# A change to a kernel

A Trainium2 kernel in raw Bass. Each change is traced through the code before it is run; then its result is given, and at the end why.

## The inputs

From the reference program:

~~~python
kernel_name = 'mk_xattn_ffn_d1_seqx_r8_2e5a33'
~~~

The reference program's inputs, by name, type and shape:

~~~text
x: float32 [32, 128, 128]
ctx_1024: float32 [32, 128, 128]
_lenS2: int32 [32]
L0_xattn_Wq: float32 [128, 128]
L0_xattn_Wk: float32 [128, 128]
L0_xattn_Wv: float32 [128, 128]
L0_xattn_Wo: float32 [128, 128]
L0_ffn_centroids: float32 [8, 128]
L0_ffn_gamma: float32 [8, 128]
L0_ffn_beta: float32 [8, 128]
L0_ffn_W1: float32 [8, 512, 128]
L0_ffn_b1: float32 [8, 512]
L0_ffn_W2: float32 [8, 128, 512]
L0_ffn_b2: float32 [8, 128]
~~~

## The kernel

This version passes the check below. Parts that the changes do not touch are left out, as marked.

~~~python
import struct
from contextlib import ExitStack
import concourse.bass as bass
from concourse import mybir
F32 = mybir.dt.float32
BF16 = mybir.dt.bfloat16
I32 = mybir.dt.int32
ALU = mybir.AluOpType
ACT = mybir.ActivationFunctionType
AX = mybir.AxisListType
def xattn_ffn_kernel(nc, x_dram, ctx_dram, lens_dram, wq_dram, wk_dram, wv_dram, wo_dram,
                     cent_dram, gamma_dram, beta_dram, w1_dram, b1_dram, w2_dram, b2_dram, out_dram):
    B, S, D = x_dram.shape
    P = 128
    H, DH = 16, D // 16
    CB = 4
    NCH = B // CB
    TOK = CB * S
    SG = 4
    SLOTS = CB * (H // SG)
    NPAIR = H // 2
    NT = 6
    HROWS = NT * DH
    SROWS = 2 * HROWS
    MROWS = SROWS + 3
    VW = 32
    QSCALE = float(DH) ** -0.5
    EPS = 1e-5
    ONE_ONE = struct.unpack("<f", struct.pack("<I", 0x3F803F80))[0]
    E, F, _ = w1_dram.shape
    FC = F // P
    T = B * S
    ROOM = T + P
    UN = 8
    NTILE = -(-(T // P + E - 1) // UN) * UN
    PW = 2 * D + 4
    GATE, TOKEN = 2 * D, 2 * D + 1
    NOWHERE = 1 << 20
    XT, QQ, CT, KK, VV, FT = 0, 1, 4, 6, 9, 12
    E_FIRST = 2
    PREPARE = (1, 3, 5, 8, 10, 12)
    SIDES = (range(FC // 2), range(FC // 2, FC))
    XN_AT = {6: (0, 1), 8: (2,), 10: (3,)}
    Z_AT = {12: (0,), 14: (1, 2), 15: (3,)}
    NPL = 7
    POS = SLOTS
    STEPS = NCH + 4
    assert S == P and D == P and DH == 8
    es = ExitStack()
    with es:
        def sb(name, shape, dt=F32):
            return es.enter_context(nc.sbuf_tensor(name, shape, dt))
        def psum(name, shape, dt=F32):
            return es.enter_context(nc.psum_tensor(name, shape, dt))
        def sem(name):
            return es.enter_context(nc.semaphore(name))
        q_scr = nc.dram_tensor("q_scr", (P, NT, TOK), BF16, kind="Internal").ap()
        k_scr = nc.dram_tensor("k_scr", (P, NT, TOK), BF16, kind="Internal").ap()
        m_scr = nc.dram_tensor("m_scr", (96, S), BF16, kind="Internal").ap()
        routed = nc.dram_tensor("routed", (E * ROOM + P, PW), F32, kind="Internal").ap()
        x_all = sb("x_all", [P, B, D])
# ... lines 62 to 67 left out
        q_parts = sb("q_parts", [P, 3, TOK], BF16)
        k_parts = sb("k_parts", [P, 3, TOK], BF16)
# ... lines 70 to 94 left out
        neg_half = sb("neg_half", [P, B])
# ... lines 96 to 113 left out
        centT = sb("centT", [P, E])
        f_stats = sb("f_stats", [P, CB, 6])
        f_mv = sb("f_mv", [P, CB, 2])
        f_neg_mean = sb("f_neg_mean", [P, CB])
        f_bias = sb("f_bias", [P, CB])
        f_vare = sb("f_vare", [P, CB])
        f_rstd = sb("f_rstd", [P, CB])
        f_rz = sb("f_rz", [P, CB])
        p_tmp = sb("p_tmp", [P, CB])
        eps_t = sb("eps_t", [P, CB])
        feats = sb("feats", [P, CB, D])
        featsT = sb("featsT", [P, TOK])
        rows = [sb(f"rows{i}", [P, CB, PW]) for i in range(2)]
# ... lines 127 to 133 left out
        before = sb("before", [P, E], BF16)
# ... lines 135 to 153 left out
        tile_expert = sb("tile_expert", [P, NTILE], I32)
# ... lines 155 to 171 left out
        names = ("weights_in ident_done x_in x_first lens_in ctx_in_s wt_done wt_copied const_done mask_done "
# ... lines 173 to 176 left out
                 "wo_done x1_done out_done0 out_done1 out_done2 out_done3 stack_init0 stack_init1 ones_init v_init pool_turn sp_turn "
                 "vec_in b2_in w_in0 w_in1 w_in2 w_in3 w1t_done w2t_done w1raw_ready w2T_ready beta_done w1T_ready b1_ready "
                 "route_init stat_step stats_ready route_vars pl_step feats_ready z_ready residual_ready best_ready choice_step here_ready before_ready rank_read fT_done fT_ready score_done "
                 "gate_exp place_step place_ready onehot_ready rank_done row_ready score_read vec_turn token_next scattered vec_turned vecT_ready "
                 "count_done table_step pad_ready padded0 padded1 table_ready tile_in0 tile_in1 tile_in2 tile_in3 tile_in4 tile_in5 tile_in6 tile_in7 "
                 "zt_done zT_ready up_done0 up_done1 w1_here w2_here hidT_ready0 hidT_ready1 down_done ysum_ready y_ready").split()
        s = {n: sem(n) for n in names}
        block = es.enter_context(nc.Block())
        CREDIT = 2
        PV_CREDIT = 4
        def load_expert(engine, e):
            engine.dma_start(w1_stage[e % 4][:, :, :], w1_dram[e].rearrange("(c f) d -> f c d", f=P)).then_inc(s[f"w_in{e % 4}"], 16)
            engine.dma_start(w2_stage[e % 4][:, :], w2_dram[e]).then_inc(s[f"w_in{e % 4}"], 16)
        def pad(engine, i):
            engine.wait_ge(s["pad_ready"], 1)
            for e in range(i * E // 2, (i + 1) * E // 2):
                row = engine.value_load(pad_place[0:1, e:e + 1], min_val=0, max_val=E * ROOM - P)
                engine.dma_start(routed[bass.ds(row, P), :], empty[:, :]).then_inc(s[f"padded{i}"], 16)
        @block.sync
        def _(sp):
            sp.dma_start(x_all[:, 0:CB, :], x_dram[0:CB].rearrange("b t d -> t b d")).then_inc(s["x_first"], 16)
            sp.dma_start(lens_i[:, :], lens_dram.rearrange("(o b) -> o b", o=1).broadcast_to([P, B])).then_inc(s["lens_in"], 16)
            sp.dma_start(x_all[:, CB:2 * CB, :], x_dram[CB:2 * CB].rearrange("b t d -> t b d")).then_inc(s["x_first"], 16)
            for i, w in enumerate((wq_dram, wk_dram, wv_dram, wo_dram)):
                sp.dma_start(w_raw[:, i, :], w).then_inc(s["weights_in"], 16)
            def load_ctx(c):
                src = ctx_dram[bass.ds(CB * c, CB)]
                sp.dma_start(ctx_in[:, :, :], src.rearrange("b t d -> t b d")).then_inc(s["ctx_in_s"], 16)
                sp.dma_start(ctx_first[:, :, :], src[:, 0:1, :].rearrange("b o d -> o b d").broadcast_to([P, CB, D])).then_inc(s["ctx_in_s"], 16)
            load_ctx(0)
            with nc.allow_non_contiguous_dma(reason="8 x 128 values"):
# ... lines 208 to 211 left out
            for c in range(2, NCH, 2):
                sp.dma_start(x_all[:, CB * c:CB * (c + 2), :], x_dram[CB * c:CB * (c + 2)].rearrange("b t d -> t b d")).then_inc(s["x_in"], 16)
            for e in range(E_FIRST):
                load_expert(sp, e)
            def load_stack(r, half, columns):
                q_rows = q_scr.rearrange("(s i d) c t -> i (d c) s t", i=2, d=DH)
                for i in range(2):
                    sp.dma_start(q_stack[r][HROWS * i:HROWS * (i + 1), :, i, columns], q_rows[i][:, :, columns]).then_inc(s["stack_in"], 16)
                sp.dma_start(k_stack[r][0:SROWS, :, columns], k_scr.rearrange("(s i) c t -> (i c) s t", i=16)[:, :, columns]).then_inc(s["stack_in"], 16)
            def step(t, r):
                k = 2 * t + r
                known = isinstance(t, int)
                if not known or 1 <= k <= NCH:
                    if not known or k >= 3:
                        sp.wait_ge(s["st_done"], SLOTS * (k - 2))
                    sp.wait_ge(s["stack_in"], 96 * (k - 1) + 48)
                    sp.sem_inc(s["sp_turn"])
                    load_stack((r + 1) % 2, 1, slice(TOK // 2, TOK))
                if not known or k < NCH - 1:
                    sp.wait_ge(s["cT_done"], k + 1)
                    sp.sem_inc(s["sp_turn"])
                    load_ctx(k + 1)
                if not known or k < NCH:
                    if not (known and k == 0):
                        sp.wait_ge(s["stack_in"], 96 * k)
                    for ready, scr, (lo, hi), parts, (first, end) in (("q_hi", q_scr, (0, 3), q_parts, (0, 1)),
                                                                     ("q_mid", q_scr, (3, 5), q_parts, (1, 2)),
                                                                     ("q_lo", q_scr, (5, 6), q_parts, (2, 3)),
                                                                     ("k_hi", k_scr, (5, 6), k_parts, (0, 1)),
                                                                     ("k_mid", k_scr, (3, 5), k_parts, (0, 2)),
                                                                     ("k_lo", k_scr, (0, 3), k_parts, (0, 3))):
                        sp.wait_ge(s[ready], k + 1)
                        part = parts[:, first:end, :]
                        if hi - lo > end - first:
                            part = part.broadcast_to([P, hi - lo, TOK])
                        sp.dma_start(scr[:, lo:hi, :], part).then_inc(s["scr_written"], 16)
                    sp.wait_ge(s["scr_written"], 96 * (k + 1))
                    if not known or k >= 2:
                        sp.wait_ge(s["st_done"], SLOTS * (k - 2) + SLOTS // 2)
                    if known and k < 2:
                        sp.wait_ge(s[f"stack_init{r}"], 1)
                    sp.sem_inc(s["sp_turn"])
                    load_stack(r, 0, slice(0, TOK // 2))
            step(0, 0)
            for e in range(E_FIRST, 4):
                load_expert(sp, e)
            sp.dma_start(b2_row[:, :, :], b2_dram.rearrange("(o e) d -> o e d", o=1).broadcast_to([P, E, D])).then_inc(s["b2_in"], 16)
            step(0, 1)
            step(1, 0)
# ... lines 261 to 267 left out
            pad(sp, 0)
            sp.wait_ge(s["scattered"], 16 * (B + 1))
            for i in range(2):
                sp.wait_ge(s[f"padded{i}"], 16 * E // 2)
            sp.wait_ge(s["table_ready"], 1)
            def load_tile(t, q):
                i = UN * t + q
                if not (isinstance(t, int) and t == 0):
                    sp.wait_ge(s["y_ready"], i - UN + 1)
                    sp.sem_inc(s["sp_turn"])
                    sp.wait_ge(s[f"out_done{q % 4}"], 16 * (2 * t + q // 4 - 1))
                    sp.sem_inc(s["sp_turn"])
                row = sp.value_load(tile_row[0:1, bass.ds(i, 1)], min_val=0, max_val=E * ROOM)
                sp.dma_start(tile_in[q], routed[bass.ds(row, P), :]).then_inc(s[f"tile_in{q}"], 16)
# ... lines 282 to 289 left out
        def _(pool):
            def stack_constants(i):
                pool.memset(q_stack[i][:, :, :, :].rearrange("p a b t -> p (a b t)").bitcast(F32), 0.0).then_inc(s[f"stack_init{i}"], 1)
            def deviations(i, bs):
                pool.wait_ge(s["vare_ready"], i + 1)
                pool.tensor_tensor(rstd[:, bs], x_vare[:, bs], neg_half[:, bs], ALU.pow).then_inc(s["ln_pow"], 1)
# ... lines 296 to 308 left out
            def constants():
                pool.memset(v_blk[1][:, :, :, :], 0.0).then_inc(s["v_init"], 1)
                stack_constants(1)
                deviations(1, slice(2 * CB, B))
                pool.memset(empty[:, :], 0.0).then_inc(s["pool_turn"], 1)
                pool.memset(eps_t[:, :], EPS)
                pool.memset(ones16[:, :], 1.0)
                pool.memset(ones_e[:, :], 1.0)
                pool.memset(before[:, :], 0.0)
                for i in range(2):
                    pool.memset(rows[i][:, :, TOKEN + 1:PW], 0.0)
                pool.memset(upto[:, :], 1.0).then_inc(s["route_init"], 1)
                pool.wait_ge(s["route_init"], 1)
                pool.memset(empty[:, TOKEN:TOKEN + 1].bitcast(I32), NOWHERE).then_inc(s["route_init"], 1)
                pool.affine_select(out=upto[:, :], in_=upto[:, :], compare_op=ALU.is_gt, fill=0.0, base=0,
                                   pattern=[[1, P]], channel_multiplier=-1)
                pool.iota(expert_id[:, :], pattern=[[1, E]], base=0, channel_multiplier=0, allow_small_or_imprecise_dtypes=True)
                pool.iota(expert_base[:, :], pattern=[[ROOM, E]], base=0, channel_multiplier=0, allow_small_or_imprecise_dtypes=True)
                pool.iota(tile_bound[:, :], pattern=[[P, T // P]], base=0, channel_multiplier=0, allow_small_or_imprecise_dtypes=True)
                pool.iota(tile_id[:, :], pattern=[[1, NTILE]], base=0, channel_multiplier=0, allow_small_or_imprecise_dtypes=True)
                pool.iota(token_f[:, :], pattern=[[S, CB]], base=0, channel_multiplier=1,
                          allow_small_or_imprecise_dtypes=True).then_inc(s["route_init"], 1)
                pool.wait_ge(s["route_init"], 3)
                pool.dma_start(routed[E * ROOM:E * ROOM + P, :], empty[:, :]).then_inc(s["scattered"], 16)
            def route_vars(c):
                steps = ((f_rstd, f_vare[:, :], neg_half[:, 0:CB], ALU.pow), (p_tmp, f_rstd[:, :], f_rstd[:, :], ALU.mult),
                         (p_tmp, p_tmp[:, :], f_mv[:, :, 1], ALU.mult), (p_tmp, p_tmp[:, :], eps_t[:, :], ALU.add),
                         (p_tmp, p_tmp[:, :], neg_half[:, 0:CB], ALU.pow), (f_rz, p_tmp[:, :], f_rstd[:, :], ALU.mult),
                         (f_bias, f_rz[:, :], f_neg_mean[:, :], ALU.mult))
                pool.wait_ge(s["route_vars"], c + 1)
                if not (isinstance(c, int) and c == 0):
                    pool.wait_ge(s["z_ready"], CB * c)
                for i, (out, a, b, op) in enumerate(steps):
                    if i:
                        pool.wait_ge(s["pl_step"], NPL * c + i)
                    pool.tensor_tensor(out[:, :], a, b, op).then_inc(s["pl_step"], 1)
                assert NPL == len(steps)
            def residual(c, buf):
                if not (isinstance(c, int) and c == 0):
                    pool.wait_ge(s["scattered"], 16 + 16 * CB * (c - 1))
                pool.wait_ge(s["feats_ready"], c + 1)
                pool.tensor_tensor(rows[buf][:, :, D:2 * D], feats[:, :, :], x_all[:, bass.ds(CB * c, CB), :], ALU.add).then_inc(s["residual_ready"], 1)
            def scatter(c, buf):
                pool.wait_ge(s["residual_ready"], c + 1)
                pool.wait_ge(s["z_ready"], CB * (c + 1))
                pool.wait_ge(s["place_ready"], c + 1)
                pool.sem_inc(s["pool_turn"])
                for b in range(CB):
                    pool.indirect_dma_start(out=routed, out_offset=bass.IndirectOffsetOnAxis(ap=place[buf][:, b:b + 1], axis=0),
                                            in_=rows[buf][:, b, :], in_offset=None).then_inc(s["scattered"], 16)
            def low_part(k, parts, rest, ready, lo):
                pool.wait_ge(s[ready], k + 1)
                pool.tensor_tensor(parts[:, 2, :], rest[:, :], parts[:, 1, :], ALU.subtract).then_inc(s[lo], 1)
            def keep_columns(c, buf):
                if isinstance(c, int) and c == 0:
                    pool.wait_ge(s["v_init"], 2)
                if not (isinstance(c, int) and c < 2):
                    pool.wait_ge(s["pv_done"], PV_CREDIT + SLOTS * (c - 1))
                pool.sem_inc(s["pool_turn"])
                pool.tensor_copy(v_blk[buf][:, :, :, DH:2 * DH],
                                 keep[:, bass.ds(CB * c, CB)].unsqueeze(2).unsqueeze(3).broadcast_to([P, CB, H, DH])).then_inc(s["keep_cols"], 1)
            def step(t, r):
                k = 2 * t + r
                known = isinstance(t, int)
                if not known or k < NCH:
                    low_part(k, q_parts, q_rest, "q_mid", "q_lo")
                if not known or 1 <= k <= NCH:
                    keep_columns(k - 1, (r + 1) % 2)
                if not known or k < NCH:
                    low_part(k, k_parts, k_rest, "k_mid", "k_lo")
                if not known or 3 <= k < NCH + 3:
                    route_vars(k - 3)
                    residual(k - 3, (r + 1) % 2)
                if not known or 4 <= k < NCH + 4:
                    scatter(k - 4, r)
            step(0, 0)
            constants()
# ... lines 386 to 393 left out
            def store(t, q):
                pool.wait_ge(s["y_ready"], UN * t + q + 1)
                pool.sem_inc(s["pool_turn"])
                pool.indirect_dma_start(out=out_rows, out_offset=bass.IndirectOffsetOnAxis(ap=tile_in[q][:, TOKEN:TOKEN + 1].bitcast(I32), axis=0),
                                        in_=y_out[q % 4], in_offset=None, bounds_check=T - 1, oob_is_err=False).then_inc(s[f"out_done{q % 4}"], 16)
            with pool.Fori(0, NTILE // UN) as t:
                for q in range(UN):
                    store(t, q)
        @block.scalar
        def _(act):
# ... lines 404 to 407 left out
            def expert_weights(e):
                r = e % 2
                act.wait_ge(s["w1t_done"], e + 1)
                if e >= 2:
                    act.wait_ge(s["beta_done"], e - 1)
                    act.wait_ge(s["w1T_ready"], e - 1)
                act.activation(w1_rawT[r][:, :], st_bank[:, r].rearrange("p a b -> p (a b)"), ACT.Copy).then_inc(s["w1raw_ready"], 1)
                act.wait_ge(s["w2t_done"], e + 1)
                act.activation(w2T[:, e, :], pv_bank[:, r, :], ACT.Copy).then_inc(s["w2T_ready"], 1)
                if E_FIRST <= e and e + 2 < E:
                    load_expert(act, e + 2)
            def normalise(c, batches):
                act.wait_ge(s["ln_done"], (1 if isinstance(c, int) and c < 2 else 2))
                for b in batches:
                    act.activation(xn[:, b, :], x_all[:, bass.ds(CB * c + b, 1), :].rearrange("p o d -> p (o d)"), ACT.Identity,
                                   bias=x_bias[:, bass.ds(CB * c + b, 1)], scale=rstd[:, bass.ds(CB * c + b, 1)]).then_inc(s["xn_ready"], 1)
            def outputs_out(c, b):
                act.wait_ge(s["pv_done"], PV_CREDIT + SLOTS * c + 4 * b + 4)
                act.wait_ge(s["oq_done"], CB * c + b + 1)
                act.activation(oT_raw[:, b % 2, :], pv_bank[:, b % 2, :], ACT.Copy).then_inc(s["otraw_ready"], 1)
            def normed_out(c, b):
                act.wait_ge(s["onT_done"], 1 + CB * c + b + 1)
                act.activation(oT_norm[:, :], misc[:, 0:S], ACT.Copy).then_inc(s["onT_ready"], 1)
            def max_out(c, half):
                act.wait_ge(s["mt_done"], 2 * c + half + 1)
                if not (isinstance(c, int) and c == 0 and half == 0):
                    act.wait_ge(s["m_in"], 16 * (2 * c + half))
                act.activation(mT[:, :], mT_ps, ACT.Copy).then_inc(s["mT_ready"], 1)
                act.wait_ge(s["mT_ready"], 2 * c + half + 1)
                act.dma_start(m_scr, mT[:, :]).then_inc(s["m_written"], 16)
            def max_rows(c, half, buf):
                act.wait_ge(s["m_written"], 16 * (2 * c + half + 1))
                act.dma_start(q_stack[buf][SROWS:MROWS, :, :, 2 * S * half:2 * S * (half + 1)].rearrange("p s i t -> p (s i) t"),
                              m_scr.rearrange("(p h b) t -> p h (b t)", p=3, b=2)).then_inc(s["m_in"], 16)
            def step(t, r):
# ... lines 443 to 448 left out
                for pos in range(POS):
# ... lines 450 to 476 left out
                    if proj and pos == kk:
                        act.wait_ge(s["k_done"], k + 1)
                        act.activation(k_parts[:, 0, :], keys_bank[:, :], ACT.Copy).then_inc(s["k_hi"], 1)
                    if proj and pos == kk + 2:
                        act.wait_ge(s["k_rest_r"], k + 1)
                        act.activation(k_parts[:, 1, :], k_rest[:, :], ACT.Copy).then_inc(s["k_mid"], 1)
                    if st and pos in (5, 9, 13):
                        outputs_out(k - 2, (pos - 5) // 4)
# ... lines 485 to 498 left out
                    if pick and pos == 3:
                        act.wait_ge(s["best_ready"], k - 3)
                        act.activation(gate_e[:, :, :], best[:, :, :], ACT.Exp, scale=-1.0).then_inc(s["gate_exp"], 1)
                    if tail and pos == FT:
                        act.wait_ge(s["fT_done"], k - 2)
                        act.activation(featsT[:, :], pj_bank[:, :], ACT.Copy).then_inc(s["fT_ready"], 1)
                    if tail and pos in Z_AT:
                        act.wait_ge(s["pl_step"], NPL * (k - 2))
                        if not (known and k == 3):
                            act.wait_ge(s["scattered"], 16 + 16 * CB * (k - 4))
                        for b in Z_AT[pos]:
                            act.activation(rows[(r + 1) % 2][:, b, 0:D], x_all[:, bass.ds(CB * (k - 3) + b, 1), :].rearrange("p o d -> p (o d)"),
                                           ACT.Identity, bias=f_bias[:, b:b + 1], scale=f_rz[:, b:b + 1]).then_inc(s["z_ready"], 1)
                    if more and pos in XN_AT and not (known and k == 1):
                        act.wait_ge(s["xT_done"], k + 1)
                        normalise(k + 1, XN_AT[pos])
# ... lines 515 to 520 left out
            step(0, 0)
            act.wait_ge(s["vec_turned"], 1)
            act.activation(centT[:, :], pj_bank[:, 0:E], ACT.Copy)
            act.activation(b1T[:, :], pj_bank[:, 64:64 + E * FC], ACT.Copy).then_inc(s["vecT_ready"], 1)
            for e in range(E_FIRST):
                expert_weights(e)
# ... lines 527 to 533 left out
            for k in range(NCH - 2, STEPS):
                step(k // 2, k % 2)
            def fetch_w1(t, q):
                i = UN * t + q
                e = act.value_load(tile_expert[0:1, bass.ds(i, 1)], min_val=0, max_val=E - 1)
                if not (isinstance(t, int) and i < 2):
                    act.wait_ge(s["up_done1"], i - 1)
                act.activation(w1_now[q % 2][:, :], w1T[:, bass.ds(e, 1), :].rearrange("p o n -> p (o n)"), ACT.Copy).then_inc(s["w1_here"], 1)
            def turned_z(t, q):
                i = UN * t + q
                act.wait_ge(s["zt_done"], i + 1)
                if not (isinstance(t, int) and i < 4):
                    act.wait_ge(s["up_done1"], i - 3)
                act.activation(zT[q % 4], (misc, pj_bank)[q % 2][:, 0:P], ACT.Copy).then_inc(s["zT_ready"], 1)
            def hidden(t, q):
                i = UN * t + q
                e = act.value_load(tile_expert[0:1, bass.ds(i, 1)], min_val=0, max_val=E - 1)
                act.wait_ge(s["up_done1"], i + 1)
                if not (isinstance(t, int) and i < 2):
                    act.wait_ge(s["down_done"], i - 1)
                for c in SIDES[1]:
                    last = act.activation(hidT[q % 2][:, P * c:P * (c + 1)], st_bank[:, q % 2, c, :], ACT.Relu,
                                          bias=b1T[:, bass.ds(FC * e + c, 1)])
                last.then_inc(s["hidT_ready1"], 1)
            pad(act, 1)
            act.wait_ge(s["table_ready"], 1)
            fetch_w1(0, 0)
            turned_z(0, 0)
            turned_z(0, 1)
            def tiles_of(t, last):
                for q in range(UN):
                    if not (last and q == UN - 1):
                        fetch_w1(t if q < UN - 1 else t + 1, (q + 1) % UN)
                    hidden(t, q)
                    if not (last and q >= UN - 2):
                        turned_z(t if q < UN - 2 else t + 1, (q + 2) % UN)
            tiles_of(0, False)
# ... lines 571 to 574 left out
        def _(dve):
            dve.sem_inc(s["max_done"], CREDIT)
            dve.sem_inc(s["x1_done"], 1)
            def ones_rows(i):
                dve.memset(k_stack[i][SROWS:MROWS, :, :].rearrange("p s t -> p (s t)").bitcast(F32), ONE_ONE).then_inc(s["ones_init"], 1)
# ... lines 580 to 583 left out
            dve.wait_ge(s["mchunk"], 1)
            dve.tensor_scalar(nonempty[:, :], lens_f[:, :], 0.0, None, ALU.is_gt).then_inc(s["mchunk"], 1)
            dve.tensor_scalar(masked_f[:, :], lens_f[:, :], key_id[:, 0:1], None, ALU.is_le).then_inc(s["mchunk"], 1)
            dve.wait_ge(s["mchunk"], 3)
            dve.tensor_tensor(tmp_a[:, :], masked_f[:, :], nonempty[:, :], ALU.mult).then_inc(s["mchunk"], 1)
            dve.wait_ge(s["mchunk"], 4)
            dve.tensor_copy(masked_i[:, :], tmp_a[:, :]).then_inc(s["mchunk"], 1)
            dve.tensor_scalar(keep[:, :], tmp_a[:, :], -1.0, 1.0, ALU.mult, ALU.add).then_inc(s["mask_done"], 1)
            def x_stats(i, lo, hi):
                if i == 0:
                    dve.wait_ge(s["x_first"], 32)
# ... lines 595 to 618 left out
            def x_scales(i, lo, hi):
                dve.wait_ge(s["ln_pow"], i + 1)
                dve.tensor_tensor(rstd[:, lo:hi], rstd[:, lo:hi], nonempty[:, lo:hi], ALU.mult).then_inc(s["rstd_ready"], 1)
                dve.wait_ge(s["rstd_ready"], i + 1)
                dve.tensor_tensor(x_bias[:, lo:hi], x_neg_mean[:, lo:hi], rstd[:, lo:hi], ALU.mult).then_inc(s["ln_done"], 1)
            def mask_ctx(c):
                dve.tensor_copy(mask_chunk[:, :], masked_i[:, bass.ds(CB * c, CB)]).then_inc(s["mchunk"], 1)
                dve.wait_ge(s["mchunk"], 6 + c)
                dve.wait_ge(s["ctx_in_s"], 32 * (c + 1))
                dve.copy_predicated(ctx_in[:, :, :], mask_chunk[:, :].unsqueeze(2).broadcast_to([P, CB, D]), ctx_first[:, :, :]).then_inc(s["ctx_ready"], 1)
# ... lines 629 to 645 left out
            def expert_weights(e):
                r = e % 2
                dve.wait_ge(s["w1raw_ready"], e + 1)
                dve.tensor_scalar(w1T[:, e, :], w1_rawT[r][:, :], gammaT[:, e:e + 1], None, ALU.mult).then_inc(s["w1T_ready"], 1)
            def hidden_bias(e):
                r = e % 2
                dve.wait_ge(s["beta_done"], e + 1)
                br = b1T[:, FC * e:FC * (e + 1)]
                dve.tensor_tensor(br, st_bank[:, r, 0, 0:FC], br, ALU.add).then_inc(s["b1_ready"], 1)
            def row_stats(c, batches):
                dve.wait_ge(s["x1_done"], 1 + CB * c + batches[-1] + 1)
                for b in batches:
                    dve.bn_stats(f_stats[:, b, :], x_all[:, bass.ds(CB * c + b, 1), :]).then_inc(s["stat_step"], 1)
            def moments(c):
                if not (isinstance(c, int) and c == 0):
                    dve.wait_ge(s["pl_step"], NPL * c)
                dve.wait_ge(s["stat_step"], CB * (c + 1))
                dve.sem_inc(s["vec_turn"])
                for b in range(CB):
                    last = dve.bn_aggr(f_mv[:, b, :], f_stats[:, b, :])
                last.then_inc(s["stats_ready"], 1)
                dve.wait_ge(s["stats_ready"], c + 1)
                dve.tensor_scalar(f_neg_mean[:, :], f_mv[:, :, 0], -1.0, None, ALU.mult)
                dve.tensor_scalar(f_vare[:, :], f_mv[:, :, 1], EPS, None, ALU.add).then_inc(s["route_vars"], 1)
            def normalise_rows(c):
                dve.wait_ge(s["pl_step"], NPL * c + 1)
                if not (isinstance(c, int) and c == 0):
                    dve.wait_ge(s["residual_ready"], c)
                    dve.wait_ge(s["fT_done"], c)
                for b in range(CB):
                    last = dve.tensor_scalar(feats[:, b, :], x_all[:, bass.ds(CB * c + b, 1), :].rearrange("p o d -> p (o d)"),
                                             f_mv[:, b, 0:1], f_rstd[:, b:b + 1], ALU.subtract, ALU.mult)
                last.then_inc(s["feats_ready"], 1)
            wide = [P, CB, E]
            every_expert = expert_id[:, :].unsqueeze(1).broadcast_to(wide)
            def choose(c, part):
                n = 3 * c
                if part == 0:
                    dve.wait_ge(s["score_done"], c + 1)
                    dve.tensor_copy(score[:, :, :], score_ps.rearrange("p (b e) -> p b e", e=E)).then_inc(s["score_read"], 1)
                    dve.wait_ge(s["score_read"], c + 1)
                    dve.tensor_reduce(best[:, :, 0], score[:, :, :], AX.X, ALU.max).then_inc(s["best_ready"], 1)
                if part == 1:
                    dve.wait_ge(s["best_ready"], c + 1)
                    dve.tensor_tensor(cand[:, :, :], score[:, :, :], best[:, :, :].broadcast_to(wide), ALU.is_lt).then_inc(s["choice_step"], 1)
                if part == 2:
                    dve.wait_ge(s["choice_step"], n + 1)
                    dve.scalar_tensor_tensor(out=cand[:, :, :], in0=cand[:, :, :], scalar=float(E), in1=every_expert,
                                             op0=ALU.mult, op1=ALU.add).then_inc(s["choice_step"], 1)
                if part == 3:
                    dve.wait_ge(s["choice_step"], n + 2)
                    dve.tensor_reduce(choice[:, :, 0], cand[:, :, :], AX.X, ALU.min).then_inc(s["choice_step"], 1)
                if part == 4:
                    dve.wait_ge(s["choice_step"], n + 3)
                    dve.tensor_tensor(onehot[:, :, :], choice[:, :, :].broadcast_to(wide), every_expert, ALU.is_equal).then_inc(s["onehot_ready"], 1)
            def placing(c, buf, part):
                if part == 0:
                    dve.wait_ge(s["onehot_ready"], c + 1)
                    with nc.allow_low_precision(reason="counts up to 32"):
                        dve.tensor_reduce(here[:, :], onehot[:, :, :].rearrange("p b e -> p e b"), AX.X, ALU.add).then_inc(s["here_ready"], 1)
# ... lines 706 to 709 left out
                    dve.tensor_scalar(gate_e[:, :, :], gate_e[:, :, :], 1.0, None, ALU.add).then_inc(s["place_step"], 1)
                if part == 1:
                    dve.wait_ge(s["rank_read"], c + 1)
                    dve.tensor_tensor(place_f[:, :, :], place_f[:, :, :], onehot[:, :, :], ALU.mult).then_inc(s["place_step"], 1)
# ... lines 714 to 720 left out
                    dve.tensor_copy(rows[buf][:, :, TOKEN].bitcast(I32), token_f[:, :]).then_inc(s["row_ready"], 1)
                    with nc.allow_low_precision(reason="whole numbers below 2**24, one of them not zero"):
                        dve.tensor_reduce(place[buf][:, :], place_f[:, :, :], AX.X, ALU.add).then_inc(s["place_ready"], 1)
                    dve.wait_ge(s["row_ready"], c + 1)
                    dve.tensor_scalar(token_f[:, :], token_f[:, :], float(TOK), None, ALU.add).then_inc(s["token_next"], 1)
                    dve.wait_ge(s["token_next"], c + 1)
            def weigh(c, b):
                oq = misc[:, :].rearrange("q (h w) -> q h w", w=VW)
                n = CB * c + b
                dve.wait_ge(s["oq_done"], CREDIT + n + 1)
                dve.reciprocal(z_inv[:, :, :], oq[:, :, DH:DH + 1]).then_inc(s["zinv_ready"], 1)
                dve.wait_ge(s["zinv_ready"], n + 1)
                dve.wait_ge(s["onT_done"], 1 + n)
                dve.tensor_tensor(o_norm[:, :, :], oq[:, :, 0:DH], z_inv[:, :, :].broadcast_to([P, H, DH]), ALU.mult).then_inc(s["on_ready"], 1)
            def add_to_x(c, b):
                dve.wait_ge(s["wo_done"], CB * c + b + 1)
                xr = x_all[:, bass.ds(CB * c + b, 1), :].rearrange("p o d -> p (o d)")
                dve.tensor_tensor(xr, misc[:, S:2 * S], xr, ALU.add).then_inc(s["x1_done"], 1)
# ... lines 739 to 816 left out
            def link(ins):
                n[0] += 1
                ins.then_inc(s["table_step"], 1)
                dve.wait_ge(s["table_step"], n[0])
            dve.wait_ge(s["count_done"], 1)
            link(dve.tensor_copy(count[:, :], pj_bank[:, 0:E]))
            dve.tensor_tensor(pad_place[:, :], count[:, :], expert_base[:, :], ALU.add).then_inc(s["pad_ready"], 1)
# ... lines 824 to 834 left out
            dve.tensor_scalar(tile_expert[:, :], tile_e[:, :, 0], float(E - 1), None, ALU.min)
            dve.tensor_scalar(tile_row[:, :], tile_b[:, :, 0], float(P), float(E * ROOM), ALU.mult, ALU.min).then_inc(s["table_ready"], 1)
            dve.wait_ge(s["table_ready"], 1)
            dve.wait_ge(s["b2_in"], 16)
            def expert_of(i):
                return dve.value_load(tile_expert[0:1, bass.ds(i, 1)], min_val=0, max_val=E - 1)
            def fetch_w2(t, q, e):
                i = UN * t + q
                if not (isinstance(t, int) and i < 2):
                    dve.wait_ge(s["down_done"], i - 1)
                dve.tensor_copy(w2_now[q % 2][:, :], w2T[:, bass.ds(e, 1), :].rearrange("p o n -> p (o n)")).then_inc(s["w2_here"], 1)
            def hidden(t, q, e):
                i = UN * t + q
                dve.wait_ge(s["up_done0"], i + 1)
                if not (isinstance(t, int) and i < 2):
                    dve.wait_ge(s["down_done"], i - 1)
                for c in SIDES[0]:
                    last = dve.tensor_scalar(hidT[q % 2][:, P * c:P * (c + 1)], s_bank[:, q % 2, c, :],
                                             b1T[:, bass.ds(FC * e + c, 1)], 0.0, ALU.add, ALU.max)
                last.then_inc(s["hidT_ready0"], 1)
            def finish(t, q, e):
                i = UN * t + q
                dve.wait_ge(s["down_done"], i + 1)
                dve.tensor_tensor(y_sum[q % 2], pv_bank[:, q % 2, 0:D], b2_row[:, bass.ds(e, 1), :].rearrange("p o n -> p (o n)"),
                                  ALU.add).then_inc(s["ysum_ready"], 1)
                if not (isinstance(t, int) and i < 4):
                    dve.wait_ge(s[f"out_done{q % 4}"], 16 * (2 * t + q // 4))
                dve.wait_ge(s["ysum_ready"], i + 1)
                dve.scalar_tensor_tensor(out=y_out[q % 4], in0=y_sum[q % 2], scalar=tile_in[q][:, GATE:GATE + 1],
                                         in1=tile_in[q][:, D:2 * D], op0=ALU.mult, op1=ALU.add).then_inc(s["y_ready"], 1)
            def tiles_of(t, first):
                e_last = None if first else expert_of(UN * t - 1)
                e = expert_of(UN * t)
                for q in range(UN):
                    hidden(t, q, e)
                    fetch_w2(t, q, e)
                    e_next = expert_of(UN * t + q + 1) if q < UN - 1 else None
                    if not (first and q == 0):
                        finish(t if q else t - 1, (q - 1) % UN, e_last)
                    e_last, e = e, e_next
            tiles_of(0, True)
            with dve.Fori(1, NTILE // UN) as t:
                tiles_of(t, False)
            finish(NTILE // UN - 1, UN - 1, expert_of(NTILE - 1))
        @block.tensor
        def _(pe):
            pe.sem_inc(s["pv_done"], PV_CREDIT)
# ... lines 882 to 889 left out
            def expert_weights(e):
                r = e % 2
                pe.wait_ge(s[f"w_in{e % 4}"], 32 * (e // 4 + 1))
                if e >= 2:
                    pe.wait_ge(s["b1_ready"], e - 1)
                    pe.wait_ge(s["w2T_ready"], e - 1)
                for c in range(FC):
                    last = pe.transpose(st_bank[:, r, c, :], w1_stage[e % 4][:, c, :], ident[:, :])
                last.then_inc(s["w1t_done"], 1)
                for c in range(FC):
                    last = pe.transpose(pv_bank[:, r, P * c:P * (c + 1)], w2_stage[e % 4][:, P * c:P * (c + 1)], ident[:, :])
                last.then_inc(s["w2t_done"], 1)
            def beta_part(e):
                pe.wait_ge(s["w1raw_ready"], e + 1)
                for c in range(FC):
                    last = pe.matmul(st_bank[:, e % 2, 0, c:c + 1], w1_rawT[e % 2][:, P * c:P * (c + 1)], betaT[:, e:e + 1], start=True, stop=True)
                last.then_inc(s["beta_done"], 1)
            def queries_first(c, b):
                n = CB * c + b
                pe.wait_ge(s["otraw_ready"], CREDIT + n + 1)
                pe.wait_ge(s["x1_done"], 1 + n)
                for g in range(4):
                    last = pe.transpose(misc[:, S * g:S * (g + 1)], oT_raw[:, b % 2, S * g:S * (g + 1)], ident[:, :])
                last.then_inc(s["oq_done"], 1)
            def heads_first(c, b):
                pe.wait_ge(s["on_ready"], CB * c + b + 1)
                pe.transpose(misc[:, 0:S], o_norm[:, :, :].rearrange("q h d -> q (h d)"), ident[:, :]).then_inc(s["onT_done"], 1)
            def through_wo(c, b):
                pe.wait_ge(s["onT_ready"], CB * c + b + 1)
                pe.matmul(misc[:, S:2 * S], oT_norm[:, :], wT[:, 3, :], start=True, stop=True).then_inc(s["wo_done"], 1)
            def turn_max(c, half):
                pe.wait_ge(s["mp_ready"], 2 * c + half + 1)
                if not (isinstance(c, int) and c == 0 and half == 0):
                    pe.wait_ge(s["mT_ready"], 2 * c + half)
                pe.transpose(mT_ps, m_parts[:, :, :, :].rearrange("q p h b -> q (p h b)"), ident16[:, :]).then_inc(s["mt_done"], 1)
            def weighed(c, b, g, buf):
                n = SG * b + g
                if n == 0:
                    pe.wait_ge(s["v_ready"], CB * (c + 1))
                    pe.wait_ge(s["keep_cols"], c + 1)
                if g == 0:
                    pe.wait_ge(s["otraw_ready"], CB * c + b + 1)
                pe.wait_ge(s["exp_done"], CREDIT + SLOTS * c + n + 1)
                for j in range(SG):
                    last = pe.matmul(pv_bank[32 * j:32 * (j + 1), b % 2, S * g:S * (g + 1)], v_blk[buf][:, b, SG * g + j, :],
                                     e_ring[:, n % 4, j, :], start=True, stop=True)
                last.then_inc(s["pv_done"], 1)
# ... lines 937 to 1078 left out
            def turn_z(t, q):
                pe.wait_ge(s[f"tile_in{q}"], 16 * (t + 1))
                pe.transpose((misc, pj_bank)[q % 2][:, 0:P], tile_in[q][:, 0:D], ident[:, :]).then_inc(s["zt_done"], 1)
            def up(t, q):
                i = UN * t + q
                pe.wait_ge(s["zT_ready"], i + 1)
                pe.wait_ge(s["w1_here"], i + 1)
                for side in range(2):
                    if not (isinstance(t, int) and i < 2):
                        pe.wait_ge(s[f"hidT_ready{side}"], i - 1)
                    for c in SIDES[side]:
                        last = pe.matmul((s_bank, st_bank)[side][:, q % 2, c, :], w1_now[q % 2][:, P * c:P * (c + 1)], zT[q % 4], start=True, stop=True)
                    last.then_inc(s[f"up_done{side}"], 1)
            def down(t, q):
                i = UN * t + q
                pe.wait_ge(s["w2_here"], i + 1)
                pe.wait_ge(s["hidT_ready0"], i + 1)
                pe.wait_ge(s["hidT_ready1"], i + 1)
                if not (isinstance(t, int) and i < 2):
                    pe.wait_ge(s["ysum_ready"], i - 1)
                for c in range(FC):
                    last = pe.matmul(pv_bank[:, q % 2, 0:D], hidT[q % 2][:, P * c:P * (c + 1)], w2_now[q % 2][:, D * c:D * (c + 1)],
                                     start=(c == 0), stop=(c == FC - 1))
                last.then_inc(s["down_done"], 1)
            def tiles_of(t, first, last):
                for q in range(UN):
                    up(t, q)
                    if not (first and q == 0):
                        down(t if q else t - 1, (q - 1) % UN)
                    if not (last and q >= UN - 2):
                        turn_z(t if q < UN - 2 else t + 1, (q + 2) % UN)
# ... lines 1110 to 1117 left out
_INS = ['x', 'ctx_1024', '_lenS2', 'L0_xattn_Wq', 'L0_xattn_Wk', 'L0_xattn_Wv', 'L0_xattn_Wo', 'L0_ffn_centroids',
        'L0_ffn_gamma', 'L0_ffn_beta', 'L0_ffn_W1', 'L0_ffn_b1', 'L0_ffn_W2', 'L0_ffn_b2']
_OUT = (32, 128, 128)
def kernel(**inputs):
# ... lines 1122 to 1127 left out
    for name in _INS:
        a = _np.ascontiguousarray(inputs[name])
        arrays[f"in_{name}_dram"] = a
        args.append(nc.dram_tensor(f"in_{name}_dram", a.shape, _mybir.dt.from_np(a.dtype), kind="ExternalInput").ap())
    out = nc.dram_tensor("out_dram", _OUT, F32, kind="ExternalOutput").ap()
# ... lines 1133 to 1136 left out
~~~

## The check

Each version is built for the chip and then run in the instruction-level simulator with its race detector on. The run must end, and the outputs must be finite and agree with the reference within bounds. A version can fail by a data race, a semaphore race, a deadlock, NaN or inf, wrong values, a read of memory that it has not written, or a refusal by the build. The simulator fills memory that was never written with NaN and refuses most reads of bytes that still belong to an earlier tile.

## Change 1, to the kernel above

~~~diff
--- before.py
+++ after.py
@@ -41,8 +41,7 @@
     PREPARE = (1, 3, 5, 8, 10, 12)
     SIDES = (range(FC // 2), range(FC // 2, FC))
     XN_AT = {6: (0, 1), 8: (2,), 10: (3,)}
-    Z_AT = {12: (0,), 14: (1, 2), 15: (3,)}
-    NPL = 7
+    NPL = 5
     POS = SLOTS
     STEPS = NCH + 4
     assert S == P and D == P and DH == 8
@@ -114,11 +113,8 @@
         centT = sb("centT", [P, E])
         f_stats = sb("f_stats", [P, CB, 6])
         f_mv = sb("f_mv", [P, CB, 2])
-        f_neg_mean = sb("f_neg_mean", [P, CB])
-        f_bias = sb("f_bias", [P, CB])
         f_vare = sb("f_vare", [P, CB])
         f_rstd = sb("f_rstd", [P, CB])
-        f_rz = sb("f_rz", [P, CB])
         p_tmp = sb("p_tmp", [P, CB])
         eps_t = sb("eps_t", [P, CB])
         feats = sb("feats", [P, CB, D])
@@ -177,8 +173,8 @@
                  "wo_done x1_done out_done0 out_done1 out_done2 out_done3 stack_init0 stack_init1 ones_init v_init pool_turn sp_turn "
                  "vec_in b2_in w_in0 w_in1 w_in2 w_in3 w1t_done w2t_done w1raw_ready w2T_ready beta_done w1T_ready b1_ready "
                  "route_init stat_step stats_ready route_vars pl_step feats_ready z_ready residual_ready best_ready choice_step here_ready before_ready rank_read fT_done fT_ready score_done "
-                 "gate_exp place_step place_ready onehot_ready rank_done row_ready score_read vec_turn token_next scattered vec_turned vecT_ready "
-                 "count_done table_step pad_ready padded0 padded1 table_ready tile_in0 tile_in1 tile_in2 tile_in3 tile_in4 tile_in5 tile_in6 tile_in7 "
+                 "gate_exp place_step place_ready onehot_ready rank_done row_ready score_read vec_turn moments_read token_next scattered vec_turned vecT_ready "
+                 "count_done table_step pad_ready padded0 padded1 table_ready tile_in0 tile_in1 tile_in2 tile_in3 tile_in4 tile_in5 tile_in6 tile_in7 empty_in "
                  "zt_done zT_ready up_done0 up_done1 w1_here w2_here hidT_ready0 hidT_ready1 down_done ysum_ready y_ready").split()
         s = {n: sem(n) for n in names}
         block = es.enter_context(nc.Block())
@@ -234,17 +230,15 @@
                 if not known or k < NCH:
                     if not (known and k == 0):
                         sp.wait_ge(s["stack_in"], 96 * k)
-                    for ready, scr, (lo, hi), parts, (first, end) in (("q_hi", q_scr, (0, 3), q_parts, (0, 1)),
-                                                                     ("q_mid", q_scr, (3, 5), q_parts, (1, 2)),
-                                                                     ("q_lo", q_scr, (5, 6), q_parts, (2, 3)),
-                                                                     ("k_hi", k_scr, (5, 6), k_parts, (0, 1)),
-                                                                     ("k_mid", k_scr, (3, 5), k_parts, (0, 2)),
-                                                                     ("k_lo", k_scr, (0, 3), k_parts, (0, 3))):
-                        sp.wait_ge(s[ready], k + 1)
-                        part = parts[:, first:end, :]
-                        if hi - lo > end - first:
-                            part = part.broadcast_to([P, hi - lo, TOK])
-                        sp.dma_start(scr[:, lo:hi, :], part).then_inc(s["scr_written"], 16)
+                    for scr, parts, ready, times in ((q_scr, q_parts, ("q_hi", "q_mid", "q_lo"), ((0, 1, 3), (1, 1, 2), (2, 1, 1))),
+                                                     (k_scr, k_parts, ("k_hi", "k_mid", "k_lo"), ((0, 1, 1), (0, 2, 1), (0, 3, 1)))):
+                        at = NT if parts is k_parts else 0
+                        for name, (part, n, copies) in zip(ready, times):
+                            sp.wait_ge(s[name], k + 1)
+                            at = at - n if parts is k_parts else at
+                            sp.dma_start(scr[:, at:at + n * copies, :], parts[:, part:part + n, :].broadcast_to([P, n * copies, TOK]) if copies > 1
+                                         else parts[:, part:part + n, :]).then_inc(s["scr_written"], 16)
+                            at = at + n * copies if parts is q_parts else at
                     sp.wait_ge(s["scr_written"], 96 * (k + 1))
                     if not known or k >= 2:
                         sp.wait_ge(s["st_done"], SLOTS * (k - 2) + SLOTS // 2)
@@ -333,11 +327,8 @@
             def route_vars(c):
                 steps = ((f_rstd, f_vare[:, :], neg_half[:, 0:CB], ALU.pow), (p_tmp, f_rstd[:, :], f_rstd[:, :], ALU.mult),
                          (p_tmp, p_tmp[:, :], f_mv[:, :, 1], ALU.mult), (p_tmp, p_tmp[:, :], eps_t[:, :], ALU.add),
-                         (p_tmp, p_tmp[:, :], neg_half[:, 0:CB], ALU.pow), (f_rz, p_tmp[:, :], f_rstd[:, :], ALU.mult),
-                         (f_bias, f_rz[:, :], f_neg_mean[:, :], ALU.mult))
+                         (p_tmp, p_tmp[:, :], neg_half[:, 0:CB], ALU.pow))
                 pool.wait_ge(s["route_vars"], c + 1)
-                if not (isinstance(c, int) and c == 0):
-                    pool.wait_ge(s["z_ready"], CB * c)
                 for i, (out, a, b, op) in enumerate(steps):
                     if i:
                         pool.wait_ge(s["pl_step"], NPL * c + i)
@@ -348,9 +339,15 @@
                     pool.wait_ge(s["scattered"], 16 + 16 * CB * (c - 1))
                 pool.wait_ge(s["feats_ready"], c + 1)
                 pool.tensor_tensor(rows[buf][:, :, D:2 * D], feats[:, :, :], x_all[:, bass.ds(CB * c, CB), :], ALU.add).then_inc(s["residual_ready"], 1)
+            def normalise_again(c, buf):
+                if not (isinstance(c, int) and c == 0):
+                    pool.wait_ge(s["scattered"], 16 + 16 * CB * (c - 1))
+                pool.wait_ge(s["pl_step"], NPL * (c + 1))
+                pool.wait_ge(s["feats_ready"], c + 1)
+                pool.tensor_tensor(rows[buf][:, :, 0:D], feats[:, :, :], p_tmp[:, :].unsqueeze(2).broadcast_to([P, CB, D]), ALU.mult).then_inc(s["z_ready"], 1)
             def scatter(c, buf):
                 pool.wait_ge(s["residual_ready"], c + 1)
-                pool.wait_ge(s["z_ready"], CB * (c + 1))
+                pool.wait_ge(s["z_ready"], c + 1)
                 pool.wait_ge(s["place_ready"], c + 1)
                 pool.sem_inc(s["pool_turn"])
                 for b in range(CB):
@@ -378,8 +375,12 @@
                     low_part(k, k_parts, k_rest, "k_mid", "k_lo")
                 if not known or 3 <= k < NCH + 3:
                     route_vars(k - 3)
+                if known and k == STEPS - 2:
+                    scatter(k - 4, r)
+                if not known or 3 <= k < NCH + 3:
                     residual(k - 3, (r + 1) % 2)
-                if not known or 4 <= k < NCH + 4:
+                    normalise_again(k - 3, (r + 1) % 2)
+                if not known or 4 <= k < NCH + 4 and k != STEPS - 2:
                     scatter(k - 4, r)
             step(0, 0)
             constants()
@@ -502,13 +503,6 @@
                     if tail and pos == FT:
                         act.wait_ge(s["fT_done"], k - 2)
                         act.activation(featsT[:, :], pj_bank[:, :], ACT.Copy).then_inc(s["fT_ready"], 1)
-                    if tail and pos in Z_AT:
-                        act.wait_ge(s["pl_step"], NPL * (k - 2))
-                        if not (known and k == 3):
-                            act.wait_ge(s["scattered"], 16 + 16 * CB * (k - 4))
-                        for b in Z_AT[pos]:
-                            act.activation(rows[(r + 1) % 2][:, b, 0:D], x_all[:, bass.ds(CB * (k - 3) + b, 1), :].rearrange("p o d -> p (o d)"),
-                                           ACT.Identity, bias=f_bias[:, b:b + 1], scale=f_rz[:, b:b + 1]).then_inc(s["z_ready"], 1)
                     if more and pos in XN_AT and not (known and k == 1):
                         act.wait_ge(s["xT_done"], k + 1)
                         normalise(k + 1, XN_AT[pos])
@@ -539,15 +533,15 @@
                 if not (isinstance(t, int) and i < 2):
                     act.wait_ge(s["up_done1"], i - 1)
                 act.activation(w1_now[q % 2][:, :], w1T[:, bass.ds(e, 1), :].rearrange("p o n -> p (o n)"), ACT.Copy).then_inc(s["w1_here"], 1)
+                return e
             def turned_z(t, q):
                 i = UN * t + q
                 act.wait_ge(s["zt_done"], i + 1)
                 if not (isinstance(t, int) and i < 4):
                     act.wait_ge(s["up_done1"], i - 3)
                 act.activation(zT[q % 4], (misc, pj_bank)[q % 2][:, 0:P], ACT.Copy).then_inc(s["zT_ready"], 1)
-            def hidden(t, q):
+            def hidden(t, q, e):
                 i = UN * t + q
-                e = act.value_load(tile_expert[0:1, bass.ds(i, 1)], min_val=0, max_val=E - 1)
                 act.wait_ge(s["up_done1"], i + 1)
                 if not (isinstance(t, int) and i < 2):
                     act.wait_ge(s["down_done"], i - 1)
@@ -561,10 +555,11 @@
             turned_z(0, 0)
             turned_z(0, 1)
             def tiles_of(t, last):
+                e = act.value_load(tile_expert[0:1, bass.ds(UN * t, 1)], min_val=0, max_val=E - 1)
                 for q in range(UN):
-                    if not (last and q == UN - 1):
-                        fetch_w1(t if q < UN - 1 else t + 1, (q + 1) % UN)
-                    hidden(t, q)
+                    e_next = None if last and q == UN - 1 else fetch_w1(t if q < UN - 1 else t + 1, (q + 1) % UN)
+                    hidden(t, q, e)
+                    e = e_next
                     if not (last and q >= UN - 2):
                         turned_z(t if q < UN - 2 else t + 1, (q + 2) % UN)
             tiles_of(0, False)
@@ -665,12 +660,12 @@
                     last = dve.bn_aggr(f_mv[:, b, :], f_stats[:, b, :])
                 last.then_inc(s["stats_ready"], 1)
                 dve.wait_ge(s["stats_ready"], c + 1)
-                dve.tensor_scalar(f_neg_mean[:, :], f_mv[:, :, 0], -1.0, None, ALU.mult)
                 dve.tensor_scalar(f_vare[:, :], f_mv[:, :, 1], EPS, None, ALU.add).then_inc(s["route_vars"], 1)
             def normalise_rows(c):
                 dve.wait_ge(s["pl_step"], NPL * c + 1)
                 if not (isinstance(c, int) and c == 0):
                     dve.wait_ge(s["residual_ready"], c)
+                    dve.wait_ge(s["z_ready"], c)
                     dve.wait_ge(s["fT_done"], c)
                 for b in range(CB):
                     last = dve.tensor_scalar(feats[:, b, :], x_all[:, bass.ds(CB * c + b, 1), :].rearrange("p o d -> p (o d)"),
@@ -852,11 +847,13 @@
                     last = dve.tensor_scalar(hidT[q % 2][:, P * c:P * (c + 1)], s_bank[:, q % 2, c, :],
                                              b1T[:, bass.ds(FC * e + c, 1)], 0.0, ALU.add, ALU.max)
                 last.then_inc(s["hidT_ready0"], 1)
-            def finish(t, q, e):
+            def add_b2(t, q, e):
                 i = UN * t + q
                 dve.wait_ge(s["down_done"], i + 1)
                 dve.tensor_tensor(y_sum[q % 2], pv_bank[:, q % 2, 0:D], b2_row[:, bass.ds(e, 1), :].rearrange("p o n -> p (o n)"),
                                   ALU.add).then_inc(s["ysum_ready"], 1)
+            def finish(t, q):
+                i = UN * t + q
                 if not (isinstance(t, int) and i < 4):
                     dve.wait_ge(s[f"out_done{q % 4}"], 16 * (2 * t + q // 4))
                 dve.wait_ge(s["ysum_ready"], i + 1)
@@ -868,14 +865,17 @@
                 for q in range(UN):
                     hidden(t, q, e)
                     fetch_w2(t, q, e)
+                    if not (first and q == 0):
+                        add_b2(t if q else t - 1, (q - 1) % UN, e_last)
                     e_next = expert_of(UN * t + q + 1) if q < UN - 1 else None
                     if not (first and q == 0):
-                        finish(t if q else t - 1, (q - 1) % UN, e_last)
+                        finish(t if q else t - 1, (q - 1) % UN)
                     e_last, e = e, e_next
             tiles_of(0, True)
             with dve.Fori(1, NTILE // UN) as t:
                 tiles_of(t, False)
-            finish(NTILE // UN - 1, UN - 1, expert_of(NTILE - 1))
+            add_b2(NTILE // UN - 1, UN - 1, expert_of(NTILE - 1))
+            finish(NTILE // UN - 1, UN - 1)
         @block.tensor
         def _(pe):
             pe.sem_inc(s["pv_done"], PV_CREDIT)
~~~

### Trace

1. Hunks in order.
- Constants: `Z_AT` removed, `NPL` 7 to 5.
- SBUF: `f_neg_mean`, `f_bias`, `f_rz` removed.
- Semaphores: `moments_read` and `empty_in` added.
- SP `step`: the six scratch stores rewritten (`q_scr`, `k_scr`, `q_parts`, `k_parts`, `scr_written`).
- Pool `route_vars`: last two steps and the `z_ready` wait removed.
- Pool: new `normalise_again` (`rows[buf][:, :, 0:D]`, `feats`, `p_tmp`); `scatter` waits `z_ready` at c + 1.
- Pool `step`: at `k == STEPS - 2`, `scatter` moves ahead of `residual`.
- ACT `step`: the normalised-row block removed. ACT tail: the expert index is carried from `fetch_w1` to `hidden`.
- DVE `moments`: the `f_neg_mean` write removed. `normalise_rows`: gains a `z_ready` wait.
- DVE tail: `finish` split into `add_b2` and `finish`.

2. Constants and removed names. Five steps remain in `route_vars`, matching `assert NPL == len(steps)`. The printed users of the three removed buffers are all removed too. The two new semaphores have no printed user; an unused semaphore orders nothing and holds up nothing.

3. SP stores. For q, `at` starts at 0: (0,1,3) gives columns 0:3 from part 0, (1,1,2) gives 3:5 from part 1, (2,1,1) gives 5:6 from part 2. For k, `at` starts at 6: one column gives 5:6 from 0:1, two give 3:5 from 0:2, three give 0:3 from 0:3. These are the old ranges in the old order, with six increments of 16 against `96 * (k + 1)`. The hunk is equivalent.

4. Arithmetic. Before, z = x * f_rz - mean * f_rz, with f_rz = p_tmp * f_rstd. Now z = feats * p_tmp, where feats = (x - mean) * f_rstd. After the fifth step p_tmp is (var * rstd² + eps)^-0.5, so the value is the same up to rounding. The operands are SBUF fp32 on Pool, shape [P, CB, D], with `p_tmp` broadcast along D, so no PSUM is involved.

5. Can `p_tmp` be read too early or overwritten too early? `normalise_again(c)` waits for `pl_step` at 5(c + 1), the completion of the fifth step. `route_vars(c+1)` writes `p_tmp` in its second step, after waiting for its own first step, which follows `normalise_again(c)` on Pool. Each Q7 core runs its share in order (the Trainium skill's GPSIMD page), and both touch the same partitions. Closed by `pool.wait_ge(s["pl_step"], NPL * c + i)`.

6. Does removing the `z_ready` wait from `route_vars` expose `f_rstd` or `f_mv`? `route_vars(c)` rewrites `f_rstd`, which `normalise_rows(c-1)` reads on DVE. Pool has already passed `feats_ready` at c in `residual(c-1)`, so that read is over. `f_vare` and `f_mv` are rewritten after DVE waits for `pl_step` at 5c, which covers Pool's reads. Closed.

7. `feats` reuse. `normalise_rows(c)` waits for `residual_ready` c, `z_ready` c and `fT_done` c. `z_ready` now rises by one per chunk, so c means that `normalise_again(c-1)` is done. That runs at Pool step c + 2 and needs only `feats_ready` c, `pl_step` 5c and old scatters. No cycle is visible.

8. `rows` and `scattered`, ordinary trip. One DMA of 16 precedes the chunks, and each chunk adds 4 * 16 = 64. At k = 7, `residual(4)` and `normalise_again(4)` wait for 16 + 64*3 = 208. The issued scatters are chunks 0 to 2 in addition to the 16, exactly 208. Only after that is `scatter(3)` issued. So when a scatter goes out, every earlier scatter has been waited for in full, and the threshold has one possible source. First trip: c = 0 skips the wait. For c = 1 the wait is 16, before `scatter(0)` is issued.

9. The exceptional trip. B = 32 and CB = 4 give NCH = 8, STEPS = 12, so it is k = 10, r = 0. At k = 9, `residual(6)` waits for 16 + 64*5 = 336 (chunks 0 to 4), then `scatter(5, 1)` issues four DMAs from `rows[1]`, bringing the total issued to 400. At k = 10 `route_vars(7)` runs, then `scatter(6, 0)` issues four more on the same semaphore, total 464. Only then does `residual(7, 1)` execute `pool.wait_ge(s["scattered"], 16 + 16 * CB * (c - 1))`, which is 400.

10. Can 400 be met without chunk 5 finished? Chunk 5 and chunk 6 may both be in flight, eight DMAs with 128 increments possible, and the wait needs 64 beyond 336. The DMA page of the Trainium skill states that two DMAs in flight sharing a semaphore can fill each other's count, and that nothing orders DMAs across the 16 engines. Early increments of `scatter(6)` can therefore stand in for late ones of `scatter(5)`. The buffer then rewritten is `rows[1]`, by `residual(7, 1)` and `normalise_again(7, 1)`, while chunk 5's rows may still be read.

11. Does something else finish `scatter(5)` before `scatter(6)` is issued? The waits of `scatter(6)` are `residual_ready` 7, `z_ready` 7 and `place_ready` 7. The first two follow only the 336 wait. `place_ready` comes from `placing`, partly left out. Its reuse of `place[0]` and `rows[0]` concerns chunk 4, which needs only 336. The printed lines supply no wait for 400 between the two scatters. The removed ACT wait at k = 10 was also 400 and is gone.

12. Does the moved scatter deadlock? `place_ready` 7 belongs to chunk 6. `normalise_rows(7)` needs only `residual_ready` 7 and `z_ready` 7, reached at Pool step 9. No printed line makes chunk 6's placing depend on Pool's `residual(7)`. No cycle found. At k = 11 `scatter(7)` runs once, so the final total stays 16 * 33.

13. ACT tail. `tiles_of` loads the expert of UN*t; for q = 0..6 `fetch_w1` returns the next tile's index, and the last q is followed in the next trip by a fresh load. `hidden` receives the index of its own tile, including in the final trip, where `e_next` is None after the last use.

14. DVE tail. `add_b2(i)` waits for `down_done` i + 1 and writes `y_sum[q % 2]`; `finish(i)` waits for `ysum_ready` i + 1 before reading it. `e_last` is still the previous tile's expert at the call. The last tile gets both calls. Closed.

15. Ranking. The single fault is step 9: one threshold on `scattered` that increments of two different chunks can meet, visible on the printed lines except for a possible unseen wait in `placing`. The overwrite of `rows[1]` follows from it. The forecast is a semaphore race at the wait in `residual(7)`, with a pass possible if the unseen lines order the two scatters.

Verdict before the run: it fails with a semaphore race (chance of passing: 33 in 100).

### Result

The version failed with a semaphore race.

~~~text
SemaphoreRace: Pool (I-1049) waits for semaphore $209 scattered >= 400, which can be met by Pool (I-1012) (incremented it to 352), Pool (I-1015) (incremented it to 368), Pool (I-1018) (incremented it to 384), Pool (I-1021) (incremented it to 400) and also by Pool (I-1038) (incremented it to 416), Pool (I-1041) (incremented it to 432), Pool (I-1044) (incremented it to 448), Pool (I-1047) (incremented it to 464): on hardware the wait may pass after either.
~~~

## Trying a fix

Steps 9 to 11 found this fault: I-1049 is the 400 wait of `residual(7, 1)`, increments to 352 through 400 are `scatter(5, 1)`, and those to 416 through 464 are the early `scatter(6, 0)`. The repair tried here waits for 400 before issuing the latter.

~~~diff
--- before.py
+++ after.py
@@ -377,4 +377,5 @@
                     route_vars(k - 3)
                 if known and k == STEPS - 2:
+                    pool.wait_ge(s["scattered"], 16 + 16 * CB * (k - 4))
                     scatter(k - 4, r)
                 if not known or 3 <= k < NCH + 3:
~~~

At k = 10 the new threshold is 16 + 64 * 6 = 400, reachable only through chunks 0 to 5. Increments of `scatter(6, 0)` then follow those that the later 400 waits count, while the scatter still precedes `residual(7, 1)`. Chunk 5 is already issued, so no deadlock is expected. The main risk is a second race in lines that are left out or in the rewritten tails. Chance of passing: 85 in 100.

The patched version passed the check.

The run confirms that the wait for 400 before `scatter(6, 0)` removes the reported race; the patched version was not run on a chip. The patch cures the fault and keeps the early scatter. It gives up the overlap of chunk 5's scatters with chunk 6's. A `scattered` semaphore per `rows` buffer could be another mend.

## Why change 1 failed

By the Trainium skill's DMA page, only a DMA's full increment shows that its data landed. Before the change, `residual(7, 1)` preceded `scatter(6, 0)` on Pool, so its own wait kept the two sets apart. A chip would be exposed too (not run): 15 engines ahead can supply the missing 64 while one still reads chunk 5's rows from `rows[1]`, which `residual(7, 1)` and `normalise_again(7, 1)` then overwrite.

The trace in hindsight. Steps 9 and 10 decided it. Step 12 is false in "`normalise_rows(7)` needs only `residual_ready` 7 and `z_ready` 7": the code also waits for `pl_step` at 5·7 + 1 = 36 and `fT_done` at 7. `pl_step` 36 comes from the first step of `route_vars(7)`, which Pool runs before the moved scatter. The line that raises `fT_done` is left out, but no printed line makes it depend on Pool's `residual(7)`, and the patched version ran to its end with the scatter still moved. Step 11 rested on left-out lines of `placing`; the result settles that nothing there orders the two scatters.

To carry over. When a DMA issue is moved ahead of a wait on the same counting semaphore, recount what is in flight at that wait: the threshold must be reachable only by the DMAs it is meant to cover, in the peeled trips too.
